# A change to a kernel

A Trainium2 kernel in raw Bass. Each change is traced through the code before it is run; then its result is given, and at the end why.

## The inputs

From the reference program:

~~~python
kernel_name = 'mk_cond_resid_d2_seqx_r8_90deb9'
~~~

The reference program's inputs, by name, type and shape:

~~~text
x: float32 [2, 512, 128]
cond_64: float32 [2, 64]
fside_16xSxS_0: float32 [16, 512, 512]
mask_BxS_bk0: bool [2, 512]
L0_cond_wt: float32 [8, 128]
L0_cond_wg: float32 [8, 64]
L0_cond_w_gate: float32 [8, 128, 64]
L0_cond_w_up: float32 [8, 128, 64]
L0_cond_w_down: float32 [8, 64, 128]
L0_cond_sw_gate: float32 [128, 128]
L0_cond_sw_up: float32 [128, 128]
L0_cond_sw_down: float32 [128, 128]
L1_cond_g_in: float32 [128]
L1_cond_null_attn_bias: float32 [16]
L1_cond_Wq: float32 [128, 1024]
L1_cond_Wkv: float32 [128, 128]
L1_cond_Wo: float32 [1024, 128]
L1_cond_g_out: float32 [128]
~~~

## The kernel

This version passes the check below. Parts that the changes do not touch are left out, as marked.

~~~python
import concourse.bass as bass
from concourse import mybir
from contextlib import ExitStack
def moe_then_attention_program(nc, x, cond, score_bias, keep_mask, wt, wg, w_gate, w_up, w_down,
                               sw_gate, sw_up, sw_down, g_in, null_bias, w_q, w_kv, w_o, g_out, out):
    f32, f32r, u8 = mybir.dt.float32, mybir.dt.float32r, mybir.dt.uint8
    bf16 = mybir.dt.bfloat16
    ALU, ACT, AX = mybir.AluOpType, mybir.ActivationFunctionType, mybir.AxisListType
    P = 128
    B, S, C = x.shape
    E, G = wg.shape
    M = w_gate.shape[2]
    H = null_bias.shape[0]
    D = w_kv.shape[1] // 2
    QT = S // P
    U = B * QT
    T = B * S
    PAIRS = H // 2
    EP = E // 2
    NM = EP + 1
    SHARED = EP
    WARM = 7
    NEG = -1.0e30
    EPS = 1e-5
    SLOPE = 0.01
    UNITS = [[(0, 3, 0)], [(0, 2, 0), (0, 0, 3 * P)], [(0, 1, 0), (1, 1, 2 * P)],
             [(1, 3, 0)], [(1, 2, 0), (1, 0, 3 * P)]]
    SLOTS = len(UNITS)
    before = [sum(len(v) for v in UNITS[:i]) for i in range(SLOTS + 1)]
    NU = before[SLOTS]
    TRI = P * QT * (QT + 1) // 2
    at_t = [7 * P, 8 * P, 4 * P, 0]
    at_j = [0, 4 * P, 8 * P, 7 * P]
    BLOCKS = [[(0, t, 0) for t in range(4)], [(0, t, 1) for t in (1, 2, 3)] + [(0, 3, 3)],
              [(1, t, 0) for t in range(4)], [(1, t, 1) for t in (1, 2, 3)] + [(1, 3, 3)],
              [(h, t, 2) for h in range(2) for t in (2, 3)]]
    PIECES = {3: [0], 4: [1, 3], 0: [2]}
    LAG = 4
    R = 2 * QT
    ctx = ExitStack()
    with ctx:
        def sb(name, shape, dt=f32):
            return ctx.enter_context(nc.sbuf_tensor(name, shape, dt))
        def sem(name):
            return ctx.enter_context(nc.semaphore(name))
# ... lines 46 to 52 left out
        wq_sb = sb("wq_sb", [P, PAIRS * P])
# ... lines 54 to 63 left out
        earlier = sb("earlier", [P, E, E])
# ... lines 65 to 96 left out
        xnT_hi = sb("xnT_hi", [P, T], f32r)
        xnT_lo = sb("xnT_lo", [P, T], f32r)
        VW = D + H
        vw = sb("vw", [P, VW])
        null_prod = sb("null_prod", [P, H * D])
        wk_hi = sb("wk_hi", [P, P], f32r)
        wk_lo = sb("wk_lo", [P, P], f32r)
        vw_hi = sb("vw_hi", [P, VW], f32r)
        vw_lo = sb("vw_lo", [P, VW], f32r)
        wq_hi = sb("wq_hi", [P, 2, P], f32r)
        wq_lo = sb("wq_lo", [P, 2, P], f32r)
        k_hi = sb("k_hi", [P, T], f32r)
        k_lo = sb("k_lo", [D + 1, T], f32r)
        v_sb = sb("v_sb", [P, U, D])
        neg_null = sb("neg_null", [P, B, H, QT])
        neg_null_now = sb("neg_null_now", [P, B, R])
        q_hi = sb("q_hi", [P, T], f32r)
        q_lo = sb("q_lo", [P, T], f32r)
        q_both = [sb(f"q_both{h}", [P, T], f32r) for h in range(2)]
        q_one = [sb(f"q_one{h}", [D + 1, T], f32r) for h in range(2)]
# ... lines 117 to 133 left out
        bank = [ctx.enter_context(nc.psum_tensor(f"bank{i}", [P, S], f32)) for i in range(8)]
        S_BANK, T_BANK, PV_BANK, X_BANK, F_BANK = bank[0:2], bank[2:4], bank[4], bank[5], bank[6:8]
        GATE_BANK, UP_BANK, Y_BANK, W_BANK = bank[0:2], bank[2:4], bank[4:8], bank[6:8]
        ld = {n: sem("ld_" + n) for n in ("x", "router", "gate", "up", "down", "sgate", "sup", "sdown",
                                          "wq", "wkv", "wo", "norm", "null", "null_v", "mask")}
        bias_ld = [sem("bias_ld_even"), sem("bias_ld_odd")]
        def sems(names, n=None):
            return [sem(x) if n is None else [sem(f"{x}_{i}") for i in range(n)] for x in names.split()]
        const_step, ident_ok, earlier_ok, pick_ok, row_of_ok = sems("const_step ident_ok earlier_ok pick_ok row_of_ok")
        leaky_ok, vw_step, wkv_split_ok, null_prod_ok = sems("leaky_ok vw_step wkv_split_ok null_prod_ok")
        wq_hi_ok, wq_split, rstd_ok, gap_ok, sum_ok = sems("wq_hi_ok wq_split rstd_ok gap_ok sum_ok")
        inv_hi_ok, inv_split_ok, nullp_ok = sems("inv_hi_ok inv_split_ok nullp_ok")
        bias_ok, null_now_ok = sems("bias_ok null_now_ok", 2)
        xT_ps, small_ps, logit_ps, gate_ps, up_ps, wT_ps, wb_ps, y_ps = sems("xT_ps small_ps logit_ps gate_ps up_ps wT_ps wb_ps y_ps")
        xnT_ps, k_ps, v_ps, nout_ps, fin_zero = sems("xnT_ps k_ps v_ps nout_ps fin_zero")
        s_ps, t_ps, pv_ps, invT_ps, wide_ps, wo_ps, npT_ps, null_ps = sems("s_ps t_ps pv_ps invT_ps wide_ps wo_ps npT_ps null_ps")
        xT_a, expo_ok, sloped_ok, wTh_ok, xnTh_ok, kh_ok = sems("xT_a expo_ok sloped_ok wTh_ok xnTh_ok kh_ok")
        exp_ok, evac_a, nexp_ok, invT_ok, wide_ok, npT_ok = sems("exp_ok evac_a nexp_ok invT_ok wide_ok npT_ok")
        dve_step, warm_ok, zero_ok, xT_v, small_ok, logit_ok, weight_ok = sems("dve_step warm_ok zero_ok xT_v small_ok logit_ok weight_ok")
        t1_ok, h_ok, wTl_ok, x1_ok, var_ok, xn_ok, xnTl_ok = sems("t1_ok h_ok wTl_ok x1_ok var_ok xn_ok xnTl_ok")
        wn_ok, kl_ok, v_ok, negnull_ok, mask_ok, place_ok = sems("wn_ok kl_ok v_ok negnull_ok mask_ok place_ok")
        neg_ok, evac_v, inv_ok, head_ok, nout_ok, result_ok = sems("neg_ok evac_v inv_ok head_ok nout_ok result_ok")
        q_ps, qhi_ok, qlo_ok, q_ok = sems("q_ps qhi_ok qlo_ok q_ok", B)
        stored = sem("stored")
        dve_passed, pool_passed = sems("dve_passed pool_passed")
        tiles = lambda a: a.rearrange("b (t p) c -> p (b t) c", p=P)
        bias_view = score_bias.rearrange("h (t p) j -> p h t j", p=P)
        cols = lambda u: slice(u * P, (u + 1) * P)
        half = lambda n: slice(n * S, (n + 1) * S)
        STEPS = [(m, n) for n in range(B) for m in [SHARED] + list(range(EP))]
        WEIGHTED = [s for s, (m, n) in enumerate(STEPS) if m != SHARED]
        def stand_alone(engine, passed):
            engine.sem_inc(passed, 1)
        def known(p):
            return isinstance(p, int)
        def back(p, b, steps):
            q, c = p - (steps + 1 - b) // 2, (b + steps) % 2
            return None if known(p) and not 0 <= q < PAIRS else (q, c)
        def lagged(p, b, i, slots):
            d = (slots - i + SLOTS - 1) // SLOTS
            step = back(p, b, d)
            return None if step is None else (*step, i - slots + d * SLOTS)
        def ordinal(p, b):
            return B * p + b
        def any_step(p, b, least):
            return not known(p) or ordinal(p, b) >= least
        def evacuated(engine, p, b, i):
            g = SLOTS * b + i
            engine.wait_ge(evac_v if g % 2 else evac_a, SLOTS * p + g // 2 + 1)
# ... lines 183 to 198 left out
        def loop(engine, body, ahead=0):
            body(0, 0, 0)
            with engine.Fori(1, PAIRS // 2 - ahead) as turn:
                body(2 * turn - 1, 1, turn - 1)
                body(2 * turn, 0, turn)
            for p in range(PAIRS - 1 - 2 * ahead, PAIRS + 1):
                body(p, p % 2, p // 2)
        block = ctx.enter_context(nc.Block())
        @block.sync
        def _(sp):
# ... lines 209 to 216 left out
            sp.dma_start(up_sb[:, 0:EP, :].rearrange("c e (k m) -> c (e k) m", k=2),
                         w_up.rearrange("e c m -> c e m")).then_inc(ld["up"], 16)
            sp.dma_start(wkv_sb[:], w_kv).then_inc(ld["wkv"], 16)
            sp.dma_start(wq_sb[:], w_q).then_inc(ld["wq"], 16)
            sp.dma_start(null_k_row[:], cond[0:1, :].broadcast_to([P, D])).then_inc(ld["null"], 16)
            sp.dma_start(null_bias_row[:], null_bias.rearrange("(a h) -> a h", a=1).broadcast_to([P, H])).then_inc(ld["null"], 16)
            sp.dma_start(down_sb[:, SHARED, :], sw_down).then_inc(ld["sdown"], 16)
            sp.dma_start(down_sb[:, 0:EP, :], w_down.rearrange("(e k) m c -> (k m) e c", k=2)).then_inc(ld["down"], 16)
            sp.dma_start(keep_row[D:D + 1, :], keep_mask.rearrange("(a b) s -> a (b s)", a=1)).then_inc(ld["mask"], 16)
            sp.dma_start(g_in_col[:], g_in.rearrange("(c a) -> c a", a=1)).then_inc(ld["norm"], 16)
            sp.dma_start(g_out_row[:], g_out.rearrange("(a c) -> a c", a=1).broadcast_to([P, C])).then_inc(ld["norm"], 16)
            for k in range(2):
                sp.dma_start(null_v_col[k * D:(k + 1) * D, :], cond[1:2, :].rearrange("a d -> d a")).then_inc(ld["null_v"], 16)
            def load_bias(p, par):
                for t in range(QT):
                    w = (t + 1) * P
                    sp.dma_start(bias_sb[:, par, :, at_t[t]:at_t[t] + w],
                                 bias_view[:, bass.ds(2 * p, 2), t, 0:w]).then_inc(bias_ld[par], 16)
            def copy_queries(p, b):
                sp.wait_ge(qhi_ok[b], p + 1)
                sp.wait_ge(qlo_ok[b], p + 1)
                if not known(p) or p > 0:
                    sp.wait_ge(s_ps, SLOTS * ordinal(p - 1, b) + SLOTS)
                for h in range(2):
                    own = slice(h * D, (h + 1) * D)
                    for to, rows, part in ((q_both[h], slice(0, D), q_hi), (q_both[h], slice(D, P), q_lo),
                                           (q_one[h], slice(0, D), q_hi)):
                        sp.dma_start(to[rows, half(b)].bitcast(f32), part[own, half(b)].bitcast(f32)).then_inc(q_ok[b], 16)
            load_bias(0, 0)
            sp.dma_start(wo_sb[:].rearrange("p (a c) -> p a c", c=C), w_o.rearrange("(a p) c -> p a c", p=P)).then_inc(ld["wo"], 16)
            load_bias(1, 1)
            copy_queries(0, 0)
            copy_queries(0, 1)
            def body(p, par, j):
                if known(p) and p + 1 >= PAIRS:
                    return
                for b in range(B):
                    copy_queries(p + 1, b)
                if not known(p) or p + 2 < PAIRS:
                    sp.wait_ge(neg_ok, NU * ordinal(p, B - 1) + NU)
                    load_bias(p + 2, par)
            loop(nc.sync, body, ahead=1)
            for n in range(B):
                sp.wait_ge(result_ok, n + 1)
                sp.dma_start(tiles(out)[:, n * QT:(n + 1) * QT, :], result[:, n * QT:(n + 1) * QT, :]).then_inc(stored, 16)
            sp.wait_ge(stored, 16 * B)
        @block.gpsimd
        def _(pool):
            steps = [0]
            def step(ins):
                steps[0] += 1
                ins.then_inc(const_step, 1)
                pool.wait_ge(const_step, steps[0])
# ... lines 270 to 280 left out
            def leaky_step(s):
                pool.wait_ge(sloped_ok, s + 1)
                if s >= 2:
                    pool.wait_ge(t1_ok, s - 1)
                pool.tensor_tensor(leaky[:, s % 2, :], gate[:, s % 2, :], sloped[:, s % 2, :], ALU.subtract).then_inc(leaky_ok, 1)
            def split_wq(p, par):
                own = wq_sb[:, bass.ds(p * P, P)]
                pool.tensor_copy(wq_hi[:, par, :], own).then_inc(wq_hi_ok, 1)
                pool.wait_ge(wq_hi_ok, p + 1)
                stand_alone(pool, pool_passed)
                pool.tensor_tensor(wq_lo[:, par, :], own, wq_hi[:, par, :].bitcast(f32), ALU.subtract).then_inc(wq_split, 1)
            def causal(par, j):
                pool.wait_ge(bias_ld[par], 16 * QT * j + 16 * QT)
                stand_alone(pool, pool_passed)
                for t in range(QT):
                    at = at_t[t] + t * P
                    diagonal = bias_sb[:, par, :, at:at + P]
                    pool.affine_select(out=diagonal, in_=diagonal, compare_op=ALU.is_ge, fill=NEG, base=0,
                                       pattern=[[0, 2], [-1, P]], channel_multiplier=1).then_inc(bias_ok[par], 1)
            def rstd_of(count, own):
                pool.wait_ge(var_ok, count)
                pool.tensor_tensor(rstd[:, own], var_eps[:, own], minus_half[:, 0:own.stop - own.start], ALU.pow).then_inc(rstd_ok, 1)
            pool.wait_ge(ld["wkv"], 16)
            for k in range(2):
                pool.tensor_copy(wk_hi[:, k * D:(k + 1) * D], wkv_sb[:, 0:D]).then_inc(vw_step, 1)
            pool.tensor_copy(vw[:, 0:D], wkv_sb[:, D:2 * D]).then_inc(vw_step, 1)
            pool.wait_ge(vw_step, 2)
            for k in range(2):
                pool.tensor_tensor(wk_lo[:, k * D:(k + 1) * D], wkv_sb[:, 0:D],
                                   wk_hi[:, k * D:(k + 1) * D].bitcast(f32), ALU.subtract).then_inc(wkv_split_ok, 1)
            leaky_step(0)
            pool.wait_ge(ld["wq"], 16)
            pool.wait_ge(ld["null"], 32)
            pool.tensor_tensor(null_prod[:].rearrange("p (h d) -> p h d", d=D), wq_sb[:].rearrange("p (h d) -> p h d", d=D),
                               null_k_row[:].unsqueeze(1).broadcast_to([P, H, D]), ALU.mult).then_inc(null_prod_ok, 1)
            for s in range(1, 4):
                leaky_step(s)
            split_wq(0, 0)
            leaky_step(4)
            leaky_step(5)
            pool.wait_ge(wn_ok, 1)
            pool.wait_ge(vw_step, 3)
            pool.tensor_copy(vw_hi[:], vw[:]).then_inc(vw_step, 1)
            leaky_step(6)
            pool.wait_ge(vw_step, 4)
            pool.tensor_tensor(vw_lo[:], vw[:], vw_hi[:].bitcast(f32), ALU.subtract).then_inc(wkv_split_ok, 1)
            for s in range(7, len(STEPS)):
                leaky_step(s)
            split_wq(1, 1)
            for q in range(2):
                rstd_of(q + 1, slice(q * QT // 2, (q + 1) * QT // 2))
# ... lines 332 to 342 left out
            def inverses(p, b):
                n = ordinal(p, b)
                pool.wait_ge(neg_ok, NU * n + NU)
                pool.tensor_tensor(null_gap[:, b, :], neg_max[:, b, :], neg_null_now[:, b, :], ALU.subtract).then_inc(gap_ok, 1)
                if not known(p) or p + 1 < PAIRS:
                    pool.wait_ge(gap_ok, n + 1)
                    stand_alone(pool, pool_passed)
                    pool.tensor_copy(neg_null_now[:, b, :].rearrange("p (h t) -> p h t", h=2),
                                     neg_null[:, b, bass.ds(2 * p + 2, 2), :]).then_inc(null_now_ok[b], 1)
                pool.wait_ge(nexp_ok, n + 1)
                pool.tensor_tensor(full_sum[:, b, :], row_sum[:, b, :], null_exp[:, b, :], ALU.add).then_inc(sum_ok, 1)
                pool.wait_ge(inv_ok, n + 1)
                stand_alone(pool, pool_passed)
                pool.tensor_copy(inv_split[:, b, 0:R], inv_sum[:, b, :]).then_inc(inv_hi_ok, 1)
                pool.wait_ge(inv_hi_ok, n + 1)
                pool.tensor_tensor(inv_split[:, b, R:2 * R], inv_sum[:, b, :], inv_split[:, b, 0:R].bitcast(f32),
                                   ALU.subtract).then_inc(inv_split_ok, 1)
                pool.tensor_tensor(null_prob[:, b * QT:(b + 1) * QT, bass.ds(2 * p, 2)].rearrange("p t h -> p h t"),
                                   null_exp[:, b, :].rearrange("p (h t) -> p h t", h=2),
                                   inv_sum[:, b, :].rearrange("p (h t) -> p h t", h=2), ALU.mult).then_inc(nullp_ok, 1)
            def body(p, par, j):
                if known(p) and p == PAIRS:
                    return
                if not known(p) or p + 1 < PAIRS:
                    causal(1 - par, j + par)
                if not known(p) or p + 2 < PAIRS:
                    pool.wait_ge(q_ps[B - 1], p + 1)
                    stand_alone(pool, pool_passed)
                    split_wq(p + 2, par)
                for b in range(B):
                    inverses(p, b)
            loop(nc.gpsimd, body, ahead=1)
            for n in range(B):
                rstd_of(2 * B + n + 1, slice(n * QT, (n + 1) * QT))
        @block.scalar
        def _(act):
            act.wait_ge(xT_ps, 1)
            nc.scalar.activation(xT[:, half(0)], bank[0][:], ACT.Copy).then_inc(xT_a, 1)
            def gate_step(s):
                act.wait_ge(gate_ps, s + 1)
                if s >= 2:
                    act.wait_ge(leaky_ok, s - 1)
                nc.scalar.activation(gate[:, s % 2, :], GATE_BANK[s % 2][:], ACT.Relu)
                nc.scalar.activation(sloped[:, s % 2, :], GATE_BANK[s % 2][:], ACT.Relu, scale=-SLOPE).then_inc(sloped_ok, 1)
            gate_step(0)
            act.wait_ge(logit_ok, 1)
            nc.scalar.activation(expo[:], logit[:], ACT.Exp, scale=0.5).then_inc(expo_ok, 1)
            for s in range(1, len(STEPS)):
                if s == 4:
                    for n in range(B):
                        act.wait_ge(wT_ps, n + 1)
                        nc.scalar.activation(weightT[0:E, half(n)], W_BANK[n][0:E, :], ACT.Copy).then_inc(wTh_ok, 1)
                gate_step(s)
            def tokens_hi(n, psum):
                act.wait_ge(xnT_ps, n + 1)
                nc.scalar.activation(xnT_hi[:, half(n)], psum[:], ACT.Copy, scale=g_in_col[:, 0:1]).then_inc(xnTh_ok, 1)
            def keys_hi(n, psum):
                act.wait_ge(k_ps, n + 1)
                nc.scalar.activation(k_hi[:, half(n)], psum[:], ACT.Copy).then_inc(kh_ok, 1)
            def queries_hi(p, b, psum):
                act.wait_ge(q_ps[b], p + 1)
                if not known(p) or p > 0:
                    act.wait_ge(q_ok[b], 96 * p)
                nc.scalar.activation(q_hi[:, half(b)], psum[:], ACT.Copy, scale=float(D) ** -0.5).then_inc(qhi_ok[b], 1)
            act.wait_ge(ld["norm"], 32)
            tokens_hi(0, bank[0])
            queries_hi(0, 0, bank[4])
            keys_hi(0, bank[2])
            tokens_hi(1, bank[1])
            keys_hi(1, bank[3])
            queries_hi(0, 1, bank[5])
            def exp_slot(p, b, i):
                n = ordinal(p, b)
                for at, (h, t, off) in enumerate(UNITS[i]):
                    w = (t + 1) * P
                    act.wait_ge(neg_ok, NU * n + before[i] + at + 1)
                    if i == 0 and any_step(p, b, 2):
                        act.wait_ge(t_ps, SLOTS * n - SLOTS)
                    nc.scalar.activation(probs[:, b, h, at_t[t]:at_t[t] + w], neg_s[:, (b + i) % 2, off:off + w], ACT.Exp,
                                         bias=neg_max[:, b, h * QT + t:h * QT + t + 1], scale=-1.0,
                                         accum_out=row_sum[:, b, h * QT + t:h * QT + t + 1]).then_inc(exp_ok, 1)
            def body(p, par, j):
                for b in range(B):
                    for i in range(SLOTS):
                        last, two = back(p, b, 1), back(p, b, 2)
                        if last and i == 4:
                            act.wait_ge(invT_ps, ordinal(*last) + 1)
                            nc.scalar.activation(inv_T[:, last[1], :], X_BANK[0:2 * R, 0:P], ACT.Copy).then_inc(invT_ok, 1)
                        if two and i == 0:
                            act.wait_ge(wide_ps, ordinal(*two) + 1)
                            nc.scalar.activation(inv_wide[:, two[1], :], X_BANK[:], ACT.Copy).then_inc(wide_ok, 1)
                        if i == 2 and (not known(p) or p + 1 < PAIRS):
                            queries_hi(p + 1, b, X_BANK)
                        done = lagged(p, b, i, LAG)
                        if done and (done[1] + done[2]) % 2 == 0:
                            evacuate(act, *done)
                        if not known(p) or p < PAIRS:
                            exp_slot(p, b, i)
                        if last and i == 0:
                            act.wait_ge(gap_ok, ordinal(*last) + 1)
                            nc.scalar.activation(null_exp[:, last[1], :], null_gap[:, last[1], :], ACT.Exp).then_inc(nexp_ok, 1)
                        if known(p) and p == PAIRS and (b, i) in ((0, 2), (1, 0)):
                            act.wait_ge(npT_ps, b + 1)
                            nc.scalar.activation(null_probT[:, half(b)], S_BANK[b][0:H, :], ACT.Copy).then_inc(npT_ok, 1)
            loop(nc.scalar, body)
        @block.vector
        def _(dve):
            steps = [0]
            def step(ins):
                steps[0] += 1
                ins.then_inc(dve_step, 1)
                dve.wait_ge(dve_step, steps[0])
# ... lines 455 to 476 left out
            def t1_step(s):
                m, n = STEPS[s]
                dve.wait_ge(leaky_ok, s + 1)
                dve.wait_ge(up_ps, s + 1)
                ins = nc.vector.tensor_tensor(hidden[:, m, half(n)], leaky[:, s % 2, :], UP_BANK[s % 2][:], ALU.mult)
                ins.then_inc(t1_ok, 1)
# ... lines 483 to 509 left out
            def h_step(r):
                m, n = STEPS[WEIGHTED[r]]
                dve.wait_ge(wb_ps, r + 1)
                dve.wait_ge(t1_ok, WEIGHTED[r] + 1)
                nc.vector.tensor_tensor(hidden[:, m, half(n)], hidden[:, m, half(n)], W_BANK[r % 2][:], ALU.mult).then_inc(h_ok, 1)
            def norm_tokens(q):
                own = slice(q * QT // 2, (q + 1) * QT // 2)
                tiles_q = range(q * QT // 2, (q + 1) * QT // 2)
                dve.wait_ge(y_ps, q + 1)
                made = Y_BANK[q][:, 0:QT // 2 * C].rearrange("p (u c) -> p u c", c=C)
                nc.vector.tensor_tensor(x1[:, own, :], x_sb[:, own, :], made, ALU.add).then_inc(x1_ok, 1)
                dve.wait_ge(x1_ok, q + 1)
                for u in tiles_q:
                    last = nc.vector.bn_stats(stats[:, u, :], x1[:, u, :])
                step(last)
                for u in tiles_q:
                    last = nc.vector.bn_aggr(moments[:, u, :], stats[:, u, :])
                step(last)
                nc.vector.tensor_scalar_add(var_eps[:, own], moments[:, own, 1], EPS).then_inc(var_ok, 1)
            def scale_tokens(q):
                dve.wait_ge(rstd_ok, q + 1)
                for u in range(q * QT // 2, (q + 1) * QT // 2):
                    last = nc.vector.tensor_scalar(xn[:, u, :], x1[:, u, :], moments[:, u, 0:1], rstd[:, u:u + 1],
                                                   ALU.subtract, ALU.mult)
                last.then_inc(xn_ok, 1)
            def queries_lo(p, b, psum):
                dve.wait_ge(qhi_ok[b], p + 1)
                if not known(p) or p > 0:
                    dve.wait_ge(q_ok[b], 96 * p)
                nc.vector.scalar_tensor_tensor(out=q_lo[:, half(b)], in0=psum[:], scalar=float(D) ** -0.5,
                                               in1=q_hi[:, half(b)].bitcast(f32), op0=ALU.mult,
                                               op1=ALU.subtract).then_inc(qlo_ok[b], 1)
            def tokens_lo(n, psum):
                dve.wait_ge(xnTh_ok, n + 1)
                nc.vector.scalar_tensor_tensor(out=xnT_lo[:, half(n)], in0=psum[:], scalar=g_in_col[:, 0:1],
                                               in1=xnT_hi[:, half(n)].bitcast(f32), op0=ALU.mult,
                                               op1=ALU.subtract).then_inc(xnTl_ok, 1)
            def keys_lo(n, psum, made):
                dve.wait_ge(kh_ok, n + 1)
                nc.vector.tensor_tensor(k_lo[0:D, half(n)], psum[0:D, :], k_hi[0:D, half(n)].bitcast(f32),
                                        ALU.subtract).then_inc(kl_ok, 1)
                dve.wait_ge(v_ps, n + 1)
                made = made[:, 0:QT * VW].rearrange("p (u w) -> p u w", w=VW)
                nc.vector.tensor_copy(v_sb[:, n * QT:(n + 1) * QT, :], made[:, :, 0:D]).then_inc(v_ok, 1)
                nc.vector.scalar_tensor_tensor(
                    out=neg_null[:, n].rearrange("p h t -> p t h"), in0=made[:, :, D:VW],
                    scalar=-float(D) ** -0.5, in1=null_bias_row[:].unsqueeze(1).broadcast_to([P, QT, H]),
                    op0=ALU.mult, op1=ALU.subtract).then_inc(negnull_ok, 1)
            t1_step(3)
            t1_step(4)
            dve.wait_ge(null_prod_ok, 1)
            nc.vector.reduce_sum(vw[:, D:VW], null_prod[:].rearrange("p (h d) -> p h d", d=D), AX.X).then_inc(wn_ok, 1)
            dve.wait_ge(ld["mask"], 16)
            nc.vector.tensor_scalar(k_lo[D:D + 1, :], keep_row[D:D + 1, :], -NEG, NEG, ALU.mult, ALU.add).then_inc(mask_ok, 1)
            dve.wait_ge(ld["null_v"], 32)
            for k in range(2):
# ... lines 566 to 568 left out
                if r + 5 < len(STEPS):
                    t1_step(r + 5)
                h_step(r)
            for q in range(2 * B):
                norm_tokens(q)
                if q == 3:
                    queries_lo(0, 0, bank[4])
                if q % 2:
                    scale_tokens(q - 1)
                    scale_tokens(q)
                if q == 1:
                    tokens_lo(0, bank[0])
            keys_lo(0, bank[2], bank[6])
            tokens_lo(1, bank[1])
            keys_lo(1, bank[3], bank[7])
            queries_lo(0, 1, bank[5])
            def score_slot(p, b, i, par, j):
                n = ordinal(p, b)
                dve.wait_ge(s_ps, SLOTS * n + i + 1)
                if any_step(p, b, 1) or i >= 2:
                    dve.wait_ge(exp_ok, NU * n + before[i] - len(UNITS[i - 1]))
                if i == 0:
                    if b == 0:
                        dve.wait_ge(bias_ok[par], QT * j + QT)
                    dve.wait_ge(null_now_ok[b], p + 1)
                stand_alone(dve, dve_passed)
                for h, t, off in UNITS[i]:
                    w = (t + 1) * P
                    r = h * QT + t
                    nc.vector.tensor_tensor_reduce(
                        out=neg_s[:, (b + i) % 2, off:off + w], in0=S_BANK[(b + i) % 2][:, off:off + w],
                        in1=bias_sb[:, par, h, at_t[t]:at_t[t] + w], scale=-1.0, scalar=neg_null_now[:, b, r:r + 1],
                        op0=ALU.add, op1=ALU.min, accum_out=neg_max[:, b, r:r + 1]).then_inc(neg_ok, 1)
            def invert(p, b):
                dve.wait_ge(sum_ok, ordinal(p, b) + 1)
                nc.vector.reciprocal(inv_sum[:, b, :], full_sum[:, b, :]).then_inc(inv_ok, 1)
            def normalise(p, b):
                dve.wait_ge(pv_ps, len(PIECES) * ordinal(p, b) + len(PIECES))
                dve.wait_ge(wide_ok, ordinal(p, b) + 1)
                nc.vector.tensor_tensor(headsT[:, half(b)], PV_BANK[:], inv_wide[:, b, :], ALU.mult).then_inc(head_ok, 1)
            def last_norm(n):
                own = slice(n * QT, (n + 1) * QT)
                dve.wait_ge(wo_ps, B * (PAIRS - 1) + n + 1)
                dve.wait_ge(null_ps, n + 1)
                for u in range(QT):
                    last = nc.vector.bn_stats(stats[:, n * QT + u, :], F_BANK[n][:, cols(u)])
                step(last)
                for u in range(n * QT, (n + 1) * QT):
                    last = nc.vector.bn_aggr(moments[:, u, :], stats[:, u, :])
                step(last)
                nc.vector.tensor_scalar_add(var_eps[:, own], moments[:, own, 1], EPS).then_inc(var_ok, 1)
            def last_centre(n):
                for u in range(n * QT, (n + 1) * QT):
                    last = nc.vector.scalar_tensor_tensor(out=normed[:, u, :], in0=F_BANK[n][:, cols(u % QT)],
                                                          scalar=moments[:, u, 0:1], in1=g_out_row[:],
                                                          op0=ALU.subtract, op1=ALU.mult)
                step(last)
            def last_scale(n):
                dve.wait_ge(rstd_ok, 2 * B + n + 1)
                for u in range(n * QT, (n + 1) * QT):
                    last = nc.vector.scalar_tensor_tensor(out=result[:, u, :], in0=normed[:, u, :], scalar=rstd[:, u:u + 1],
                                                          in1=x1[:, u, :], op0=ALU.mult, op1=ALU.add)
                last.then_inc(result_ok, 1)
            def body(p, par, j):
                for b in range(B):
                    for i in range(SLOTS):
                        one, two = back(p, b, 1), back(p, b, 2)
                        if not known(p) or p < PAIRS:
                            score_slot(p, b, i, par, j)
                        if two and i == 0:
                            normalise(*two)
                        done = lagged(p, b, i, LAG)
                        if done and (done[1] + done[2]) % 2 == 1:
                            evacuate(dve, *done)
                        if one and i == 1:
                            invert(*one)
                        if i == 2 and (not known(p) or p + 1 < PAIRS):
                            queries_lo(p + 1, b, X_BANK)
                        if known(p) and p == 0 and b == 1 and i == 2:
                            dve.wait_ge(nout_ps, 1)
                            nc.vector.tensor_copy(null_out[:], bank[6][0:H, 0:C]).then_inc(nout_ok, 1)
                        if known(p) and p == PAIRS and (b, i) == (0, 4):
                            last_norm(0)
                        if known(p) and p == PAIRS and (b, i) == (1, 0):
                            last_centre(0)
                            last_scale(0)
                            last_norm(1)
                            last_centre(1)
                            last_scale(1)
            loop(nc.vector, body)
        @block.tensor
        def _(pe):
            def mm(o, a, b, start=True, stop=True, loose=False):
                return nc.tensor.matmul(o, a, b, start=start, stop=stop, skip_group_check=loose)
            def three(o, a_hi, a_lo, b_hi, b_lo):
                mm(o, a_hi, b_hi, True, False)
                mm(o, a_lo, b_hi, False, False)
                return mm(o, a_hi, b_lo, False, True)
            def keep_warm(count, psum):
                for _ in range(count):
                    mm(psum[:], zero_bf[:, 0:P], zero_bf[:])
# ... lines 670 to 681 left out
            def gate_of(s):
                m, n = STEPS[s]
                if s == 0:
                    pe.wait_ge(ld["sgate"], 16)
                    pe.wait_ge(xT_a, 1)
                if s == 1:
                    pe.wait_ge(ld["gate"], 16)
                if s >= 2:
                    pe.wait_ge(sloped_ok, s - 1)
                mm(GATE_BANK[s % 2][:], gate_sb[:, m, :], xT[:, half(n)]).then_inc(gate_ps, 1)
            def up_of(s):
                m, n = STEPS[s]
                if s == 0:
                    pe.wait_ge(ld["sup"], 16)
                if s == 1:
                    pe.wait_ge(ld["up"], 16)
                if s >= 2:
                    pe.wait_ge(t1_ok, s - 1)
                mm(UP_BANK[s % 2][:], up_sb[:, m, :], xT[:, half(n)]).then_inc(up_ps, 1)
# ... lines 701 to 709 left out
            def weights_wide(r):
                m, n = STEPS[WEIGHTED[r]]
                pe.wait_ge(wTl_ok, B)
                if r >= 2:
                    pe.wait_ge(h_ok, r - 1)
                mm(W_BANK[r % 2][:], pick_r[:, m, :], weightT[:, half(n)]).then_inc(wb_ps, 1)
            def down(n, part):
                pe.wait_ge(h_ok, EP * (n + 1))
                if n == 0 and part == 0:
                    pe.wait_ge(ld["down"], 16)
                    pe.wait_ge(ld["sdown"], 16)
                q = 2 * n + part
                for u in range(QT // 2):
                    for m in range(NM):
                        last = mm(Y_BANK[q][:, cols(u)], hidden[:, m, cols(q * QT // 2 + u)], down_sb[:, m, :], m == 0, m == NM - 1)
                last.then_inc(y_ps, 1)
            def tokensT(n, psum):
                pe.wait_ge(xn_ok, 2 * n + 2)
                for u in range(QT):
                    last = nc.tensor.transpose(psum[:, cols(u)], xn[:, n * QT + u, :], ident[:])
                last.then_inc(xnT_ps, 1)
            def queries(p, b, par, psum):
                three(psum[:], wq_hi[:, par, :], wq_lo[:, par, :], xnT_hi[:, half(b)], xnT_lo[:, half(b)]).then_inc(q_ps[b], 1)
            def keys(n, psum):
                three(psum[:], wk_hi[:], wk_lo[:], xnT_hi[:, half(n)], xnT_lo[:, half(n)]).then_inc(k_ps, 1)
            def values_made(n, psum):
                for u in range(QT):
                    own = cols(n * QT + u)
                    last = three(psum[:, u * VW:(u + 1) * VW], xnT_hi[:, own], xnT_lo[:, own], vw_hi[:], vw_lo[:])
                last.then_inc(v_ps, 1)
# ... lines 740 to 760 left out
            pe.wait_ge(sloped_ok, len(STEPS))
            tokensT(0, bank[0])
            down(1, 1)
            pe.wait_ge(t1_ok, len(STEPS))
            pe.wait_ge(h_ok, len(WEIGHTED))
            pe.wait_ge(wkv_split_ok, 3)
            pe.wait_ge(wq_split, 1)
            pe.wait_ge(xnTl_ok, 1)
            queries(0, 0, 0, bank[4])
            keys(0, bank[2])
            pe.wait_ge(x1_ok, 3)
            values_made(0, bank[6])
            keep_warm(5, bank[5])
            tokensT(1, bank[1])
            keep_warm(7, bank[5])
            pe.wait_ge(xnTl_ok, 2)
            keys(1, bank[3])
            values_made(1, bank[7])
            queries(0, 1, 0, bank[5])
            def scores(p, b, i):
                n = ordinal(p, b)
                if i == 0:
                    pe.wait_ge(q_ok[b], 96 * p + 96)
                if any_step(p, b, 1) or i >= 2:
                    pe.wait_ge(neg_ok, NU * n + before[i] - len(UNITS[i - 1]))
                for h, t, off in UNITS[i]:
                    w = (t + 1) * P
                    o = S_BANK[(b + i) % 2][:, off:off + w]
                    mm(o, q_both[h][:, cols(b * QT + t)], k_hi[:, b * S:b * S + w], True, False)
                    last = mm(o, q_one[h][:, cols(b * QT + t)], k_lo[:, b * S:b * S + w], False, True)
                last.then_inc(s_ps, 1)
            def transposes(p, b, i):
                n = ordinal(p, b)
                pe.wait_ge(exp_ok, NU * n + before[3 if i < 2 else SLOTS])
                if any_step(p, b, 1) or i >= 2:
                    evacuated(pe, *lagged_any(p, b, i, 2))
                for c, (h, t, k) in enumerate(BLOCKS[i]):
                    at = at_t[t] + k * P
                    last = nc.tensor.transpose(T_BANK[(b + i) % 2][:, cols(c)], probs[:, b, h, at:at + P], ident[:])
                last.then_inc(t_ps, 1)
            def lagged_any(p, b, i, slots):
                d = (slots - i + SLOTS - 1) // SLOTS
                return p - (d + 1 - b) // 2, (b + d) % 2, i - slots + d * SLOTS
            def weigh_values(p, b, piece):
                n = ordinal(p, b)
                tiles_k = PIECES[piece]
                if tiles_k == [0]:
                    for i in (0, 2):
                        evacuated(pe, p, b, i)
                    if any_step(p, b, 1):
                        pe.wait_ge(head_ok, n)
                else:
                    for i in ((1, 3) if piece == 4 else (4,)):
                        evacuated(pe, p, b, i)
                for k in tiles_k:
                    w = (QT - k) * P
                    for h in range(2):
                        last = mm(PV_BANK[h * D:(h + 1) * D, k * P:S], v_sb[:, b * QT + k, :],
                                  probsT[:, b, h, at_j[k]:at_j[k] + w], k == 0, k == 2, loose=True)
                last.then_inc(pv_ps, 1)
            def inverse_T(p, b):
                n = ordinal(p, b)
                if not known(p) or n + 1 < B * (PAIRS - 1):
                    at, c = (p, 1) if b == 0 else (p + 1, 0)
                    pe.wait_ge(qlo_ok[c], at + 2)
                else:
                    pe.wait_ge(wide_ok, n)
                pe.wait_ge(inv_split_ok, ordinal(p, b) + 1)
                nc.tensor.transpose(X_BANK[0:2 * R, 0:P], inv_split[:, b, :].bitcast(f32), ident[:]).then_inc(invT_ps, 1)
            def inverse_wide(p, b):
                pe.wait_ge(invT_ok, ordinal(p, b) + 1)
                if known(p) and ordinal(p, b) == 0:
                    pe.wait_ge(row_of_ok, 1)
                for t in range(QT):
                    last = mm(X_BANK[:, cols(t)], row_of_r[:, t, :], inv_T[:, b, :])
                last.then_inc(wide_ps, 1)
            def project(p, b):
                pe.wait_ge(head_ok, ordinal(p, b) + 1)
                for u in range(QT):
                    last = mm(F_BANK[b][:, cols(u)], headsT[:, cols(b * QT + u)], wo_sb[:, bass.ds(p * C, C)],
                              False, False, loose=True)
                last.then_inc(wo_ps, 1)
            def null_T(n):
                pe.wait_ge(nullp_ok, B * PAIRS - B + n + 1)
                pe.wait_ge(neg_ok, NU * B * PAIRS - (0 if n else len(UNITS[SLOTS - 1])))
                for u in range(QT):
                    last = nc.tensor.transpose(S_BANK[n][0:H, cols(u)], null_prob[:, n * QT + u, :], ident[:])
                last.then_inc(npT_ps, 1)
            def null_share(n):
                pe.wait_ge(npT_ok, n + 1)
                for u in range(QT):
                    last = mm(F_BANK[n][:, cols(u)], null_probT[:, cols(n * QT + u)], null_out[:], False, False, loose=True)
                last.then_inc(null_ps, 1)
            pe.wait_ge(kl_ok, B)
            pe.wait_ge(v_ok, B)
            pe.wait_ge(negnull_ok, B)
            pe.wait_ge(qlo_ok[0], 1)
            pe.wait_ge(mask_ok, 1)
            pe.wait_ge(zero_ok, 2)
            def body(p, par, j):
                for b in range(B):
                    for i in range(SLOTS):
                        one, two = back(p, b, 1), back(p, b, 2)
                        if not known(p) or p < PAIRS:
                            scores(p, b, i)
                        done = lagged(p, b, i, LAG)
                        drain = known(p) and p == PAIRS
                        if done:
                            transposes(*done)
                        if drain and (b, i) == (0, 3):
                            inverse_T(*one)
                        if drain and (b, i) == (0, 4):
                            inverse_wide(*one)
                        if done and done[2] >= 3:
                            weigh_values(done[0], done[1], done[2])
                        if i == LAG % SLOTS and one:
                            weigh_values(*one, 0)
                        if i == 1 and (not known(p) or p + 1 < PAIRS):
                            pe.wait_ge(wq_split, p + 2)
                            if any_step(p, b, 2):
                                pe.wait_ge(wide_ok, ordinal(p, b) - 1)
                            else:
                                pe.wait_ge(qlo_ok[1], 1)
                            queries(p + 1, b, 1 - par, X_BANK)
                        if drain and (b, i) == (0, 1):
                            null_T(0)
                        if i == 2 and two and not (drain and b == 1):
                            project(*two)
                        if drain and (b, i) == (0, 3):
                            null_share(0)
                        if i == 3 and one and not drain:
                            inverse_T(*one)
                        if drain and (b, i) == (0, 4):
                            null_T(1)
                        if i == 4 and one and not drain:
                            inverse_wide(*one)
                        if drain and (b, i) == (1, 0):
                            null_share(1)
                            project(*two)
                        if known(p) and p == 0 and b == 1:
                            if i == 1:
                                pe.wait_ge(place_ok, 2)
                                pe.wait_ge(ld["wo"], 16)
                                for a in range(PAIRS):
                                    last = mm(bank[6][0:H, 0:C], place_v[:, a * H:(a + 1) * H], wo_sb[:, a * C:(a + 1) * C],
                                              a == 0, a == PAIRS - 1)
                                last.then_inc(nout_ps, 1)
                            if i == 4:
                                pe.wait_ge(nout_ok, 1)
                                for n in range(B):
                                    mm(F_BANK[n][:], zero_bf[:, 0:P], zero_bf[:], True, False, loose=True).then_inc(fin_zero, 1)
            loop(nc.tensor, body)
_INS = ["x", "cond_64", "fside_16xSxS_0", "mask_BxS_bk0", "L0_cond_wt", "L0_cond_wg", "L0_cond_w_gate", "L0_cond_w_up",
        "L0_cond_w_down", "L0_cond_sw_gate", "L0_cond_sw_up", "L0_cond_sw_down", "L1_cond_g_in",
        "L1_cond_null_attn_bias", "L1_cond_Wq", "L1_cond_Wkv", "L1_cond_Wo", "L1_cond_g_out"]
def kernel(**inputs):
# ... lines 917 to 921 left out
    for name in _INS:
        a = np.ascontiguousarray(inputs[name])
        arrays[name + "_dram"] = a
        args.append(nc.dram_tensor(name + "_dram", a.shape, mybir.dt.from_np(a.dtype), kind="ExternalInput").ap())
    x = inputs["x"]
    args.append(nc.dram_tensor("out_dram", tuple(x.shape), mybir.dt.float32, kind="ExternalOutput").ap())
# ... lines 928 to 931 left out
~~~

## The check

Each version is built for the chip and then run in the instruction-level simulator with its race detector on. The run must end, and the outputs must be finite and agree with the reference within bounds. A version can fail by a data race, a semaphore race, a deadlock, NaN or inf, wrong values, a read of memory that it has not written, or a refusal by the build. The simulator fills memory that was never written with NaN and refuses most reads of bytes that still belong to an earlier tile. The race detector takes semaphore waits and drains, with what follows from them, as order. Queue order serves between TensorE's matmuls and transposes, except in the row-tile case below; on another engine it does not order a compute instruction's write after an earlier compute instruction's read, whatever the distance. It also counts as data races, when nothing orders them, two engines on one PSUM bank and 32-partition quadrant, reads included; two matmuls from different row tiles of one tiling mode into one bank and quadrant; and two Pool instructions in which different Q7 cores both read or both write the same 16 partitions, the cores being counted from each operand's start partition. A wait on an engine's compute instruction covers its earlier compute instructions. Most reads of SBUF or PSUM bytes last written under another tensor's name are refused, padding included.

## Change 1, to the kernel above

~~~diff
--- before.py
+++ after.py
@@ -105,6 +105,8 @@
         vw_lo = sb("vw_lo", [P, VW], f32r)
         wq_hi = sb("wq_hi", [P, 2, P], f32r)
         wq_lo = sb("wq_lo", [P, 2, P], f32r)
+        first_w_hi = sb("first_w_hi", [P, 2, 2, D], f32r)
+        first_w_lo = sb("first_w_lo", [P, 2, 2, D], f32r)
         k_hi = sb("k_hi", [P, T], f32r)
         k_lo = sb("k_lo", [D + 1, T], f32r)
         v_sb = sb("v_sb", [P, U, D])
@@ -154,6 +156,7 @@
         wn_ok, kl_ok, v_ok, negnull_ok, mask_ok, place_ok = sems("wn_ok kl_ok v_ok negnull_ok mask_ok place_ok")
         neg_ok, evac_v, inv_ok, head_ok, nout_ok, result_ok = sems("neg_ok evac_v inv_ok head_ok nout_ok result_ok")
         q_ps, qhi_ok, qlo_ok, q_ok = sems("q_ps qhi_ok qlo_ok q_ok", B)
+        first_w_ok, first_ps, first_hi, first_one, first_lo = sems("first_w_ok first_ps first_hi first_one first_lo")
         stored = sem("stored")
         dve_passed, pool_passed = sems("dve_passed pool_passed")
         tiles = lambda a: a.rearrange("b (t p) c -> p (b t) c", p=P)
@@ -233,10 +236,9 @@
                     sp.dma_start(bias_sb[:, par, :, at_t[t]:at_t[t] + w],
                                  bias_view[:, bass.ds(2 * p, 2), t, 0:w]).then_inc(bias_ld[par], 16)
             def copy_queries(p, b):
-                sp.wait_ge(qhi_ok[b], p + 1)
-                sp.wait_ge(qlo_ok[b], p + 1)
-                if not known(p) or p > 0:
-                    sp.wait_ge(s_ps, SLOTS * ordinal(p - 1, b) + SLOTS)
+                sp.wait_ge(qhi_ok[b], p)
+                sp.wait_ge(qlo_ok[b], p)
+                sp.wait_ge(s_ps, SLOTS * ordinal(p - 1, b) + SLOTS)
                 for h in range(2):
                     own = slice(h * D, (h + 1) * D)
                     for to, rows, part in ((q_both[h], slice(0, D), q_hi), (q_both[h], slice(D, P), q_lo),
@@ -245,8 +247,6 @@
             load_bias(0, 0)
             sp.dma_start(wo_sb[:].rearrange("p (a c) -> p a c", c=C), w_o.rearrange("(a p) c -> p a c", p=P)).then_inc(ld["wo"], 16)
             load_bias(1, 1)
-            copy_queries(0, 0)
-            copy_queries(0, 1)
             def body(p, par, j):
                 if known(p) and p + 1 >= PAIRS:
                     return
@@ -286,7 +286,7 @@
             def split_wq(p, par):
                 own = wq_sb[:, bass.ds(p * P, P)]
                 pool.tensor_copy(wq_hi[:, par, :], own).then_inc(wq_hi_ok, 1)
-                pool.wait_ge(wq_hi_ok, p + 1)
+                pool.wait_ge(wq_hi_ok, p)
                 stand_alone(pool, pool_passed)
                 pool.tensor_tensor(wq_lo[:, par, :], own, wq_hi[:, par, :].bitcast(f32), ALU.subtract).then_inc(wq_split, 1)
             def causal(par, j):
@@ -315,14 +315,19 @@
                                null_k_row[:].unsqueeze(1).broadcast_to([P, H, D]), ALU.mult).then_inc(null_prod_ok, 1)
             for s in range(1, 4):
                 leaky_step(s)
-            split_wq(0, 0)
+            first = wq_sb[:, 0:P].rearrange("p (h d) -> p h d", d=D)
+            for k in range(2):
+                pool.tensor_copy(first_w_hi[:, :, k, :], first).then_inc(vw_step, 1)
+            pool.wait_ge(vw_step, 5)
+            for k in range(2):
+                pool.tensor_tensor(first_w_lo[:, :, k, :], first, first_w_hi[:, :, k, :].bitcast(f32), ALU.subtract).then_inc(first_w_ok, 1)
             leaky_step(4)
             leaky_step(5)
             pool.wait_ge(wn_ok, 1)
             pool.wait_ge(vw_step, 3)
             pool.tensor_copy(vw_hi[:], vw[:]).then_inc(vw_step, 1)
             leaky_step(6)
-            pool.wait_ge(vw_step, 4)
+            pool.wait_ge(vw_step, 6)
             pool.tensor_tensor(vw_lo[:], vw[:], vw_hi[:].bitcast(f32), ALU.subtract).then_inc(wkv_split_ok, 1)
             for s in range(7, len(STEPS)):
                 leaky_step(s)
@@ -366,8 +371,9 @@
                 if not known(p) or p + 1 < PAIRS:
                     causal(1 - par, j + par)
                 if not known(p) or p + 2 < PAIRS:
-                    pool.wait_ge(q_ps[B - 1], p + 1)
-                    stand_alone(pool, pool_passed)
+                    if not known(p) or p > 0:
+                        pool.wait_ge(q_ps[B - 1], p)
+                        stand_alone(pool, pool_passed)
                     split_wq(p + 2, par)
                 for b in range(B):
                     inverses(p, b)
@@ -400,17 +406,22 @@
                 act.wait_ge(k_ps, n + 1)
                 nc.scalar.activation(k_hi[:, half(n)], psum[:], ACT.Copy).then_inc(kh_ok, 1)
             def queries_hi(p, b, psum):
-                act.wait_ge(q_ps[b], p + 1)
-                if not known(p) or p > 0:
-                    act.wait_ge(q_ok[b], 96 * p)
+                act.wait_ge(q_ps[b], p)
+                if not known(p) or p > 1:
+                    act.wait_ge(q_ok[b], 96 * p - 96)
                 nc.scalar.activation(q_hi[:, half(b)], psum[:], ACT.Copy, scale=float(D) ** -0.5).then_inc(qhi_ok[b], 1)
+            def first_queries_hi(b):
+                for h in range(2):
+                    act.wait_ge(first_ps, 2 * b + h + 1)
+                    nc.scalar.activation(q_both[h][:, half(b)], bank[4 + h][:], ACT.Copy, scale=float(D) ** -0.5).then_inc(first_hi, 1)
+                    nc.scalar.activation(q_one[h][0:D, half(b)], bank[4 + h][0:D, :], ACT.Copy, scale=float(D) ** -0.5).then_inc(first_one, 1)
             act.wait_ge(ld["norm"], 32)
             tokens_hi(0, bank[0])
-            queries_hi(0, 0, bank[4])
+            first_queries_hi(0)
             keys_hi(0, bank[2])
             tokens_hi(1, bank[1])
             keys_hi(1, bank[3])
-            queries_hi(0, 1, bank[5])
+            first_queries_hi(1)
             def exp_slot(p, b, i):
                 n = ordinal(p, b)
                 for at, (h, t, off) in enumerate(UNITS[i]):
@@ -533,12 +544,18 @@
                                                    ALU.subtract, ALU.mult)
                 last.then_inc(xn_ok, 1)
             def queries_lo(p, b, psum):
-                dve.wait_ge(qhi_ok[b], p + 1)
-                if not known(p) or p > 0:
-                    dve.wait_ge(q_ok[b], 96 * p)
+                dve.wait_ge(qhi_ok[b], p)
+                if not known(p) or p > 1:
+                    dve.wait_ge(q_ok[b], 96 * p - 96)
                 nc.vector.scalar_tensor_tensor(out=q_lo[:, half(b)], in0=psum[:], scalar=float(D) ** -0.5,
                                                in1=q_hi[:, half(b)].bitcast(f32), op0=ALU.mult,
                                                op1=ALU.subtract).then_inc(qlo_ok[b], 1)
+            def first_queries_lo(b):
+                for h in range(2):
+                    dve.wait_ge(first_hi, 2 * b + h + 1)
+                    low = q_both[h][D:P, half(b)]
+                    nc.vector.scalar_tensor_tensor(out=low, in0=bank[4 + h][D:P, :], scalar=float(D) ** -0.5, in1=low.bitcast(f32),
+                                                   op0=ALU.mult, op1=ALU.subtract).then_inc(first_lo, 1)
             def tokens_lo(n, psum):
                 dve.wait_ge(xnTh_ok, n + 1)
                 nc.vector.scalar_tensor_tensor(out=xnT_lo[:, half(n)], in0=psum[:], scalar=g_in_col[:, 0:1],
@@ -572,7 +589,7 @@
             for q in range(2 * B):
                 norm_tokens(q)
                 if q == 3:
-                    queries_lo(0, 0, bank[4])
+                    first_queries_lo(0)
                 if q % 2:
                     scale_tokens(q - 1)
                     scale_tokens(q)
@@ -581,7 +598,7 @@
             keys_lo(0, bank[2], bank[6])
             tokens_lo(1, bank[1])
             keys_lo(1, bank[3], bank[7])
-            queries_lo(0, 1, bank[5])
+            first_queries_lo(1)
             def score_slot(p, b, i, par, j):
                 n = ordinal(p, b)
                 dve.wait_ge(s_ps, SLOTS * n + i + 1)
@@ -730,6 +747,10 @@
                 last.then_inc(xnT_ps, 1)
             def queries(p, b, par, psum):
                 three(psum[:], wq_hi[:, par, :], wq_lo[:, par, :], xnT_hi[:, half(b)], xnT_lo[:, half(b)]).then_inc(q_ps[b], 1)
+            def first_queries(b):
+                for h in range(2):
+                    w_hi, w_lo = (w[:, h].rearrange("p k d -> p (k d)") for w in (first_w_hi, first_w_lo))
+                    three(bank[4 + h][:], w_hi, w_lo, xnT_hi[:, half(b)], xnT_lo[:, half(b)]).then_inc(first_ps, 1)
             def keys(n, psum):
                 three(psum[:], wk_hi[:], wk_lo[:], xnT_hi[:, half(n)], xnT_lo[:, half(n)]).then_inc(k_ps, 1)
             def values_made(n, psum):
@@ -764,23 +785,29 @@
             pe.wait_ge(t1_ok, len(STEPS))
             pe.wait_ge(h_ok, len(WEIGHTED))
             pe.wait_ge(wkv_split_ok, 3)
-            pe.wait_ge(wq_split, 1)
+            pe.wait_ge(first_w_ok, 2)
             pe.wait_ge(xnTl_ok, 1)
-            queries(0, 0, 0, bank[4])
+            first_queries(0)
             keys(0, bank[2])
             pe.wait_ge(x1_ok, 3)
             values_made(0, bank[6])
-            keep_warm(5, bank[5])
+            keep_warm(2, bank[7])
             tokensT(1, bank[1])
-            keep_warm(7, bank[5])
+            keep_warm(7, bank[7])
             pe.wait_ge(xnTl_ok, 2)
             keys(1, bank[3])
             values_made(1, bank[7])
-            queries(0, 1, 0, bank[5])
+            pe.wait_ge(first_one, 2)
+            pe.wait_ge(first_lo, 2)
+            first_queries(1)
             def scores(p, b, i):
                 n = ordinal(p, b)
                 if i == 0:
-                    pe.wait_ge(q_ok[b], 96 * p + 96)
+                    if known(p) and p == 0:
+                        pe.wait_ge(first_one, 2 * b + 2)
+                        pe.wait_ge(first_lo, 2 * b + 2)
+                    else:
+                        pe.wait_ge(q_ok[b], 96 * p)
                 if any_step(p, b, 1) or i >= 2:
                     pe.wait_ge(neg_ok, NU * n + before[i] - len(UNITS[i - 1]))
                 for h, t, off in UNITS[i]:
@@ -822,7 +849,7 @@
                 n = ordinal(p, b)
                 if not known(p) or n + 1 < B * (PAIRS - 1):
                     at, c = (p, 1) if b == 0 else (p + 1, 0)
-                    pe.wait_ge(qlo_ok[c], at + 2)
+                    pe.wait_ge(qlo_ok[c], at + 1)
                 else:
                     pe.wait_ge(wide_ok, n)
                 pe.wait_ge(inv_split_ok, ordinal(p, b) + 1)
@@ -854,7 +881,6 @@
             pe.wait_ge(kl_ok, B)
             pe.wait_ge(v_ok, B)
             pe.wait_ge(negnull_ok, B)
-            pe.wait_ge(qlo_ok[0], 1)
             pe.wait_ge(mask_ok, 1)
             pe.wait_ge(zero_ok, 2)
             def body(p, par, j):
@@ -876,11 +902,12 @@
                         if i == LAG % SLOTS and one:
                             weigh_values(*one, 0)
                         if i == 1 and (not known(p) or p + 1 < PAIRS):
-                            pe.wait_ge(wq_split, p + 2)
+                            pe.wait_ge(wq_split, p + 1)
                             if any_step(p, b, 2):
                                 pe.wait_ge(wide_ok, ordinal(p, b) - 1)
                             else:
-                                pe.wait_ge(qlo_ok[1], 1)
+                                pe.wait_ge(first_one, 2 * B)
+                                pe.wait_ge(first_lo, 2 * B)
                             queries(p + 1, b, 1 - par, X_BANK)
                         if drain and (b, i) == (0, 1):
                             null_T(0)
~~~

### Trace

1. Hunks in order.
- New SBUF tensors `first_w_hi`, `first_w_lo`, `[P, 2, 2, D]` f32r.
- Five new semaphores: `first_w_ok first_ps first_hi first_one first_lo`.
- `copy_queries`: `qhi_ok`/`qlo_ok` waits drop to `p`; the `s_ps` wait becomes unconditional.
- `copy_queries(0, 0)` and `(0, 1)` removed from SP.
- `split_wq`: `wq_hi_ok` wait drops to `p`.
- Pool: `split_wq(0, 0)` replaced by doubled copies into `first_w_*`; `vw_step` waits 5 and 6.
- Pool loop: `q_ps[1]` wait drops to `p`, skipped at p = 0.
- ACT: `queries_hi` counts shift; `first_queries_hi` reads banks 4, 5 into `q_both`, `q_one`.
- DVE: `queries_lo` counts shift; `first_queries_lo` rewrites `q_both[h][D:P]`; two call sites swapped.
- PE: `first_queries` writes banks 4, 5; `keep_warm` moves from bank 5 to bank 7; `scores`, `inverse_T` and loop waits shift; the `qlo_ok[0]` wait is removed.

2. Sizes. `q_both` stacks rows `0:D` and `D:P`, so D = 64. `Y_BANK = bank[4:8]` with `q` in `range(2 * B)` gives B = 2; `at_t` has four entries, QT = 4, S = 512. The constant 96 is six DMAs × 16 per `copy_queries` call, which agrees. SBUF grows by 2 × 1 KiB per partition; the total cannot be formed from the printed lines.

3. Pool prologue. `vw_step` runs 1, 2 (`wk_hi`), 3 (`vw`), then 4, 5 (`first_w_hi`). `pool.wait_ge(vw_step, 5)` needs all five, so both copies have finished before the subtractions read `first_w_hi`. The `vw_hi` copy makes 6, and `pool.wait_ge(vw_step, 6)` guards `vw_lo`. `wq_sb` is loaded: `pool.wait_ge(ld["wq"], 16)` stands earlier. All operands are SBUF, start at partition 0 and cover 128 partitions, so each core keeps its own 16. PE waits `first_w_ok` ≥ 2, both subtractions. Closed.

4. `split_wq`. The first call is now `split_wq(1, 1)`: first increment, wait `wq_hi_ok` ≥ 1. Call p is the p-th increment of `wq_split`, and PE's `queries(p + 1, ...)` waits `p + 1`. At p = 0, `split_wq(2, 0)` writes slot 0, which nobody has touched, so no wait is owed. At p = 1, `split_wq(3, 1)` overwrites slot 1, last read by `queries(1, 1)`, the first increment of `q_ps[1]`; the wait is ≥ 1. A middle trip p = 3 waits 3 for `queries(3, 1)`. The counts match.

5. Shifted query counts. Pair p ≥ 1 makes the p-th increment of `q_ps[b]`, `qhi_ok[b]`, `qlo_ok[b]`, and its copies bring `q_ok[b]` to 96p. `scores(1, b, 0)` waits 96; `scores(3, b, 0)` waits 288. `queries_hi(2, b)` waits 96, the copies of pair 1 that read `q_hi`; pair 1 has no earlier reader. `inverse_T(0, 0)` has `at, c = (0, 1)` and waits `qlo_ok[1]` ≥ 1, which is `queries_lo(1, 1)`, the last reader of `X_BANK`. `copy_queries(1, b)` waits `s_ps` ≥ 5b + 5, the last score matmul that reads `q_both` for pair 0. All consistent.

6. Do ACT and DVE collide on bank 4 + h? DVE waits only `first_hi`, so ACT's second activation can overlap it. ACT reads `bank[4 + h][0:D, :]`, partitions 0–63; DVE reads `bank[4 + h][D:P, :]`, partitions 64–127. The Trainium skill, PSUM — Partial Sum Buffer, states that two engines collide on one bank and quadrant while different quadrants of one bank run clean. These are quadrants 0–1 against 2–3. ACT's full-bank read is ordered by `dve.wait_ge(first_hi, 2 * b + h + 1)`. The DVE instruction has one PSUM input and one SBUF input, and its output coincides exactly with `in1`.

7. Who writes what `scores(0, b, 0)` reads? `q_both[h]` is written in full by ACT, rows 64–127 again by DVE, `q_one[h][0:D]` by ACT, all under their own names. PE waits `first_one` and `first_lo` ≥ 2b + 2; the `first_one` wait covers ACT's earlier `first_hi` writes. Row D of `q_one` is written, if anywhere, in lines left out. With `first_w[:, h]` holding head h's 64 columns twice, both halves of the bank carry the same query: hi above, remainder below, the layout the DMAs produced.

8. `first_queries(0)` writes bank 4 and now bank 5, which are `Y_BANK[0]` and `Y_BANK[1]`, read by `norm_tokens(0)` and `(1)`. PE has waited `xnTl_ok` ≥ 1, raised by `tokens_lo(0, ...)` on DVE after both. Ordered. `first_queries(1)` rewrites them after `first_one` ≥ 2 and `first_lo` ≥ 2. The removed `qlo_ok[0]` wait is replaced by these. `queries(1, 0)` into bank 5 waits for both at 4, and the first `weigh_values` into bank 4 follows that wait on PE.

9. `keep_warm(2, bank[7])`. Bank 7 is `Y_BANK[3]`. `down(1, 1)` fills `Y_BANK[3][:, cols(u)]` and raises `y_ps` to 4. DVE's `norm_tokens(3)` reads it in `tensor_tensor(x1[:, own, :], x_sb[:, own, :], made, ALU.add)` and raises `x1_ok` to 4. `keep_warm` issues `mm(psum[:], zero_bf[:, 0:P], zero_bf[:])` with `start=True`, an overwrite on all 128 partitions of that bank. Is the overwrite ordered after the DVE read?

10. PE's printed waits before it:
- `sloped_ok`, `t1_ok`, `h_ok`: raised before any `norm_tokens`.
- `xn_ok` ≥ 2 in `tokensT(0)`: `scale_tokens(1)`, at q = 1.
- `wkv_split_ok` ≥ 3, `first_w_ok` ≥ 2: Pool instructions that precede `rstd_of` and follow only `t1_ok` and `wn_ok` waits on DVE.
- `xnTl_ok` ≥ 1: at q = 1.
- `pe.wait_ge(x1_ok, 3)`: `norm_tokens(2)`, which frees bank 6 for `values_made(0, bank[6])`, and one short of bank 7.

The first wait that covers `norm_tokens(3)` is `xn_ok` ≥ 4 inside `tokensT(1, bank[1])`, which comes after `keep_warm(2, bank[7])`. The PE lines left out come before `down(1, 1)`, on which `norm_tokens(3)` depends, so they cannot order it. With bank 5 the `x1_ok` ≥ 3 wait sufficed, since its reader was q = 1. With bank 7 the PE write and the DVE read are unordered, on the same bank, quadrants and columns 0–255.

11. Remaining places. `keep_warm(7, bank[7])` follows `xn_ok` ≥ 4 and is safe, as is `values_made(1, bank[7])`. Is there a cycle? `first_queries_lo(0)` needs `first_ps` 1–2, which needs only `xnTl_ok` ≥ 1 from earlier on DVE; `scale_tokens(3)` then releases `tokensT(1)`. `first_queries(1)` needs `first_lo` ≥ 2, raised at q = 3. Each new semaphore is raised only by compute instructions of one engine, so its waits name one instruction each.

12. Weighing. The semaphore shifts, the new tensors and banks 4 and 5 all close on a printed line. One fault stays: `keep_warm(2, bank[7])` against the read of `Y_BANK[3]` in `norm_tokens(3)`. No chain of waits orders the pair on any schedule, so the detector should report it. Zeroed MoE output in `x1` and wrong values would be only a later consequence, and only if PE wins. The forecast is a data race on PSUM bank 7.

Verdict before the run: it fails with a data race (chance of passing: 4 in 100).

### Result

The version failed with a data race.

~~~text
PsumBankConflict: PSUM bank conflict (core 0): PE WRITE(bank7) and the earlier DVE READ(bank7) both use PSUM bank 7, partitions 0-31, and nothing orders them: the earlier instruction is DVE instruction #75 and engine PE is only synchronized with DVE instructions through #69.
Prior Instruction I-1371 : DVE TensorTensor wait:S[y_ps]>=4 out=[dt.float32@x1_set+768:[[1024, 128], [1, 256]]] in=[dt.float32@x_sb_set+768:[[1024, 128], [1, 256]], dt.float32@bank7_set:[[512, 128], [1, 256]]] op=AluOpType.add  update:S[x1_ok]++1
Current Instruction I-2109 :  PE Matmult out=[dt.float32@bank7_set:[[512, 128], [1, 512]]] in=[dt.bfloat16@zero_bf_set:[[512, 128], [1, 512]], dt.bfloat16@zero_bf_set:[[512, 128], [1, 128]]] start_tensor_calc=True stop_tensor_calc=True tile_size=(128, 128) tile_position=(0, 0) 
~~~

## Trying a fix

Step 10 found this fault: I-2109 is the first matmul of `keep_warm(2, bank[7])`, and I-1371, DVE #75, is the add of `norm_tokens(3)`. PE is synchronized only through DVE #69. A wait for I-1371's own `x1_ok` increment, the fourth, is missing before that matmul.

~~~diff
--- before.py
+++ after.py
@@ -792,4 +792,5 @@
             pe.wait_ge(x1_ok, 3)
             values_made(0, bank[6])
+            pe.wait_ge(x1_ok, 4)
             keep_warm(2, bank[7])
             tokensT(1, bank[1])
~~~

The fourth `x1_ok` increment is I-1371's own, so the warm matmuls now follow its read. The wait cannot deadlock: `norm_tokens(3)` needs `y_ps` at 4, which `down(1, 1)` raises earlier on PE. `values_made(0, bank[6])` keeps its count of 3, and the later writes to bank 7 follow in queue order. No memory is added. What remains is a second fault hidden in the shifted query counts or in left-out lines, though the printed counts agree. Chance of passing: 91 in 100.

The patched version passed the check.

The run confirms that the wait orders the warm-up writes after the DVE read, with no further fault in the check; the patched version was not run on a chip. It cures the fault and keeps the change. Given up is any overlap of the two warm-up matmuls with `norm_tokens(3)`'s add. Moving that call behind `tokensT(1, bank[1])`, whose `xn_ok` ≥ 4 wait covers the read, would also serve.

## Why change 1 failed

The rule comes from the message and from the Trainium skill, PSUM — Partial Sum Buffer: two engines on one bank and quadrant need an ordering. Before the change the target was `bank[5]`, read by `norm_tokens(1)`, which `x1_ok` ≥ 3 covered.

A chip is exposed too (not run): the page says an overlap raises `PSUM_COLLISION` and mostly gives the reader wrong data, and if PE came first, zeros would replace the expert output added into `x1`.

The trace in hindsight. The forecast before the first run was right. Steps 9 and 10 decided it, and both hold.

Step 7 left row D of `q_one` to left-out lines, and step 10 set aside the left-out PE lines by their place before `down(1, 1)`. The patched version passes with everything else unchanged. For the check, that supports the row D assumption, the split-quadrant reads of banks 4 and 5 in step 6, and the shifted counts of steps 4 and 5, though no run tested those hunks alone.

To carry over. When dummy or warm-up matmuls are moved to another PSUM bank, resolve every alias of that bank, find the last reads and writes of its quadrants on each other engine that come before, and check that the PE waits before the first such matmul cover them, directly or through other waits. Accesses that come after the matmuls must be ordered behind them in the same way.
